# A change to a kernel

A Trainium2 kernel in raw Bass. Each change is traced through the code before it is run; then its result is given, and at the end why.

## The inputs

From the reference program:

~~~python
kernel_name = 'mk_flamingo_gated_d4_seqx_r8_2cd954'
~~~

The reference program's inputs, by name, type and shape:

~~~text
x: float32 [32, 64, 256]
ctx_2048: float32 [32, 64, 256]
mask_BxS2_bk0: bool [32, 64]
g_xattn: float32 [4]
g_ffn: float32 [4]
L0_ffn_gate_w: float32 [8, 256]
L0_ffn_w1: float32 [8, 256, 176]
L0_ffn_w3: float32 [8, 256, 176]
L0_ffn_w2: float32 [8, 176, 256]
L0_ffn_sw1: float32 [256, 352]
L0_ffn_sw3: float32 [256, 352]
L0_ffn_sw2: float32 [352, 256]
L1_xattn_Wq: float32 [256, 256]
L1_xattn_Wg: float32 [256, 256]
L1_xattn_bg: float32 [256]
L1_xattn_Wkv: float32 [512, 256]
L1_xattn_Wo: float32 [256, 256]
L1_ffn_router_w: float32 [8, 256]
L1_ffn_gate_w: float32 [8, 512, 256]
L1_ffn_up_w: float32 [8, 512, 256]
L1_ffn_down_w: float32 [8, 256, 512]
L2_xattn_Wq: float32 [256, 256]
L2_xattn_Wk: float32 [64, 256]
L2_xattn_Wv: float32 [64, 256]
L2_xattn_Wfc: float32 [256, 256]
L2_xattn_bfc: float32 [256]
L2_ffn_W1: float32 [7, 256, 256]
L2_ffn_Wg: float32 [7, 256, 256]
L2_ffn_W2: float32 [7, 256, 256]
L2_ffn_Ws1: float32 [256, 256]
L2_ffn_Wsg: float32 [256, 256]
L2_ffn_Ws2: float32 [256, 256]
L2_ffn_gate_w: float32 [256, 7]
L2_ffn_gate_b: float32 [7]
L2_ffn_biases: float32 [7]
L3_xattn_decay: float32 []
L3_xattn_W_in: float32 [256, 256]
L3_xattn_b_in: float32 [256]
L3_xattn_W_out: float32 [256, 256]
L3_xattn_b_out: float32 [256]
L3_xattn_gamma: float32 [256]
L3_xattn_beta: float32 [256]
L3_ffn_w1: float32 [1024, 256]
L3_ffn_w2: float32 [256, 1024]
~~~

## The kernel

This version passes the check below. Parts that the changes do not touch are left out, as marked.

~~~python
from contextlib import ExitStack
import numpy as np
import concourse.bass as bass
from concourse import mybir
ACT = mybir.ActivationFunctionType
ALU = mybir.AluOpType
AX = mybir.AxisListType
F32 = mybir.dt.float32
F32R = mybir.dt.float32r
BF16 = mybir.dt.bfloat16
F16 = mybir.dt.float16
I32 = mybir.dt.int32
# ... lines 13 to 15 left out
P = 128
D = 256
DC = D // P
BATCH, SEQ = 32, 64
TOK = BATCH * SEQ
# ... lines 21 to 38 left out
def build_program(nc, io):
    ctx = ExitStack()
    with ctx:
# ... lines 42 to 48 left out
        ident = sb("ident", [P, P])
# ... lines 50 to 76 left out
        bank = [ctx.enter_context(nc.psum_tensor(f"bank{i}", [P, 512], F32)) for i in range(8)]
        def over(name, base, at, shape, dt=F32):
# ... lines 79 to 115 left out
        def hold(eng, s, value):
            eng.wait_ge(s, value)
            eng.sem_inc(passed, 1)
        def linker(eng, s, base=0):
# ... lines 120 to 273 left out
        RING = 4
        ctx_here = sems("ctx_here", "0 1 2 3")
        RING_LOADS = 16 * TILES // RING
        def inside(t):
            return not isinstance(t, int) or 0 <= t < TILES
# ... lines 279 to 289 left out
        def layer0_attention(before, done):
# ... lines 291 to 297 left out
            score, prob, probT = lay(2, P), lay(2, P), lay(2, P)
            neg_max, total, inv, scale = lay(2), lay(RING), lay(2), lay(2)
# ... lines 300 to 305 left out
            SOFT = 3
            IN, SCORE, TURN, OUT = bank[0:2], bank[2:4], bank[4:6], bank[6:8]
# ... lines 308 to 357 left out
            def vector(dve):
# ... lines 359 to 374 left out
                def step(t, k):
# ... lines 376 to 396 left out
                    if inside(t - 2):
                        dve.wait_ge(s.out, t - 1)
                        hold(dve, s.sums, t * 2 - 2)
                        dve.scalar_tensor_tensor(x_tile(t - 2), OUT[j][:, 0:D], scale[:, j:j + 1], x_tile(t - 2), ALU.mult, ALU.add).then_inc(done, 1)
# ... lines 401 to 411 left out
            def tensor(pe):
                tensor_in(pe, 0, 0)
                def step(t, k):
# ... lines 415 to 424 left out
                    if inside(t - 1):
                        hold(pe, s.exp, t)
                        pe.transpose(TURN[1 - j][:, 0:P], prob[:, 1 - j, :], ident[:, :]).then_inc(s.probT_ps, 1)
                    if inside(t - 2):
# ... lines 429 to 431 left out
                        pe.matmul(OUT[j][:, 0:D], probT[:, j, :], flat(context[:, ds(t - 2, 1), :]), start=True, stop=True).then_inc(s.out, 1)
                over_tiles(pe, step)
            return sync, gpsimd, scalar, vector, tensor
        route_sems = sems("route", "loaded zeroed w_tp w logits_ps logitsT turned_ps kept chain soft exp")
        route_counts = [(0, 0)]
        def make_router(name, use, lay, scratch, lead, experts, top, gate, w_rows, dram_w, dram_b=None, dram_bias=None, lean=False):
            r = Names()
            r.loaded, r.zeroed, r.w_tp, r.w, r.logits_ps, r.logitsT, r.turned_ps, r.kept, r.chain, r.soft, r.exp = route_sems
# ... lines 440 to 446 left out
            if not lean:
                prob, key = lay(TILES, E), lay(TILES, E)
                small, inv = lay(TILES), lay(TILES)
# ... lines 450 to 520 left out
            def scalar_last(act):
                act.wait_ge(r.soft, use + 1)
                act.activation(prob, r.logits, ACT.Exp).then_inc(r.exp, 1)
# ... lines 524 to 539 left out
            def vector_prob(dve):
                link = links[0]
                dve.wait_ge(r.exp, use + 1)
# ... lines 543 to 559 left out
            def vector_shares(dve):
# ... lines 561 to 564 left out
                dve.tensor_scalar(r.shares[:, lead:lead + E, :].rearrange("p e t -> p t e"), prob, gate, None, ALU.mult).then_inc(r.chain, 1)
# ... lines 566 to 605 left out
        def gated_experts(name, sublayer, split, turn, gate, before, done, experts, top, router_args, chunks, outputs, groups, load, up_width, down_chunks, more_steps=()):
# ... lines 607 to 620 left out
            NC = len(chunks)
            UNITS = BLOCKS * NC
# ... lines 623 to 651 left out
            def gpsimd(pool):
                if was.groups == 0:
                    pool.sem_inc(s.raw_free, 1)
                pool.wait_ge(*before)
# ... lines 656 to 735 left out
            def vector(dve):
                dve.wait_ge(*before)
# ... lines 738 to 746 left out
                dve.sem_inc(done, TILES)
# ... lines 748 to 789 left out
            def tensor(pe):
                pe.wait_ge(*before)
# ... lines 792 to 797 left out
                def group(n, slot):
                    tensor_group(pe, n, slot)
                    pe.wait_ge(s.down, was.units + (n + 1) * UNITS + 2)
# ... lines 801 to 804 left out
        whole_sems = sems("whole", "raw size total chain ternary tern shifted w_tp w up relu once prod peak pair rate turned "
                            "wholeT down acc")
        tern_raw = sems("tern_raw", "0 1 2")
        def make_ternary():
            w = Names()
            E, I = 8, 512
# ... lines 811 to 916 left out
        IN_RING, OUT_RING, AHEAD_IN = 7, 4, 4
        ROW = D + 2
# ... lines 919 to 934 left out
        def make_sorter(E, K, NT, EACH, use, gate, router, small, lay, p, rows, columns, biased, everywhere=False):
# ... lines 936 to 948 left out
            prob, key = (lay(TILES, E), lay(TILES, E)) if biased else (None, logits)
# ... lines 950 to 968 left out
            def vector_choose(dve):
                link = links[0]
                dve.wait_ge(router.kept, router.all_kept)
                if biased:
# ... lines 973 to 975 left out
                    dve.wait_ge(router.exp, use + 1)
# ... lines 977 to 994 left out
                if not biased:
                    dve.tensor_tensor(ex[:, 1:K, :], peak[:, 1:K, :], peak[:, 0:1, :].to_broadcast([P, K - 1, TILES]), ALU.subtract).then_inc(router.soft, 1)
            def vector_pay(dve):
# ... lines 998 to 1003 left out
                else:
                    dve.wait_ge(router.exp, use + 1)
# ... lines 1006 to 1031 left out
            def vector_hot(dve, k):
                dve.tensor_tensor(rows[k], counting[:, :].unsqueeze(1).to_broadcast([P, TILES, P]),
                                  low[:, k, :].unsqueeze(2).to_broadcast([P, TILES, P]), ALU.is_equal).then_inc(p.hot, 1)
# ... lines 1035 to 1038 left out
                dve.tensor_tensor(columns[k][:, :, 1, :], columns[k][:, :, 0, :],
                                  counting[:, k * TILES:(k + 1) * TILES].unsqueeze(2).to_broadcast(n), ALU.mult).then_inc(p.hot, 1)
# ... lines 1041 to 1107 left out
        def make_sorted_rows(name, E, K):
            g = Names()
            g.K, g.NT = K, K * TILES + E - 1
            g.sorted = nc.dram_tensor(name + "_sorted", (g.NT * P, ROW), F32, kind="Internal").ap()
            g.tokens = nc.dram_tensor(name + "_tokens", (TOK, D), F32, kind="Internal").ap()
            g.outputs = nc.dram_tensor(name + "_outputs", (K * TOK + g.NT * P, D), F32, kind="Internal").ap()
# ... lines 1114 to 1133 left out
        def clear_sync(sp, g):
            rows = g.sorted.rearrange("(j p) w -> p j w", p=P)
            sp.wait_ge(made, 6)
            sp.dma_start(rows[:, :, 0:D], clear_row[:, :].unsqueeze(1).to_broadcast([P, g.NT, D])).then_inc(cleared, 16)
            sp.dma_start(rows[:, :, D:ROW], clear_place[:, 0:g.NT, :]).then_inc(cleared, 16)
        def sorted_experts(name, sublayer, split, turn, gate, before, done, g, experts, top, inner, shared_inner, router_args, at,
                           load_shared, load_routed, steps_at, beside):
            E, K, I, SI, NT = experts, top, inner, shared_inner, g.NT
# ... lines 1142 to 1145 left out
            NC = len(chunks)
            UNITS = BLOCKS * NC
# ... lines 1148 to 1193 left out
            got = over(name + "_got", work_at, -2048, [P, IN_RING, ROW])
# ... lines 1195 to 1219 left out
            def high_there(eng, e):
                if e in ON_VECTOR:
                    eng.wait_ge(p.hi_late, e - ON_VECTOR[0] + 1)
                else:
                    eng.wait_ge(p.hi, e + 1 - len([x for x in ON_VECTOR if x < e]))
            def staged(eng, e):
                eng.wait_ge(p.stage[e % STAGES], 16 * load_routed.count * (e // STAGES + 1))
# ... lines 1227 to 1244 left out
            def sync(sp):
# ... lines 1246 to 1267 left out
                for t in range(TILES):
                    if t >= LINES:
                        sp.wait_ge(sent[t % LINES], sent_up_to(t - LINES))
                    rows = g.tokens[t * P:(t + 1) * P, :].unsqueeze(1).to_broadcast([P, K, D])
                    sp.dma_start(lines[t % LINES][:, :, 0:D], rows).then_inc(p.rows[t % LINES], 16)
                for t in range(TILES - LINES, TILES):
                    sp.wait_ge(sent[t % LINES], sent_up_to(t))
                for j in range(NT):
# ... lines 1276 to 1280 left out
                    sp.dma_start(got[:, j % IN_RING, :], g.sorted[j * P:(j + 1) * P, :]).then_inc(s.here[j % AHEAD_IN], 16)
# ... lines 1282 to 1284 left out
                rows = g.outputs[0:K * TOK, :].rearrange("(k t p) d -> t p k d", k=K, p=P)
                for t in range(TILES):
                    if t >= OUT_RING:
                        sp.wait_ge(s.acc, t - OUT_RING + 1)
                    sp.dma_start(y_back[:, t % OUT_RING, :, :], rows[t]).then_inc(s.back[t % OUT_RING], 16)
                beside.behind_sync(sp)
            def gpsimd(pool):
                pool.wait_ge(*before)
# ... lines 1293 to 1319 left out
                for t in range(TILES):
# ... lines 1321 to 1323 left out
                    pool.wait_ge(p.rows[t % LINES], 16 * (t // LINES + 1))
# ... lines 1325 to 1334 left out
                for t in range(TILES):
                    pool.wait_ge(s.back[t % OUT_RING], 16 * (t // OUT_RING + 1))
                    for k in range(1, K):
                        if k > 1:
                            pool.wait_ge(s.pair, t * (K - 1) + k - 1)
                        pool.tensor_tensor(y_back[:, t % OUT_RING, 0, :], y_back[:, t % OUT_RING, 0, :], y_back[:, t % OUT_RING, k, :],
                                           ALU.add).then_inc(s.pair, 1)
# ... lines 1342 to 1344 left out
            def scalar(act):
                act.wait_ge(*before)
# ... lines 1347 to 1363 left out
                for u in range(UNITS):
# ... lines 1365 to 1367 left out
                    if u == 0:
                        act.wait_ge(router.soft, split + 1)
                        act.activation(ex[:, 1:K, :], ex[:, 1:K, :], ACT.Exp).then_inc(router.exp, 1)
# ... lines 1371 to 1376 left out
                for j in range(NT + 2):
# ... lines 1378 to 1390 left out
                    if j >= 2:
# ... lines 1392 to 1395 left out
                        act.activation(y_out[:, i % OUT_RING, :], bank[6 + i % 2][:, 0:D], ACT.Copy,
                                       scale=got[:, i % IN_RING, D + 1:D + 2]).then_inc(s.out, 1)
# ... lines 1398 to 1407 left out
            def vector_choose(dve):
# ... lines 1409 to 1426 left out
                dve.tensor_tensor(ex[:, 1:K, :], peak[:, 1:K, :], peak[:, 0:1, :].to_broadcast([P, K - 1, TILES]), ALU.subtract).then_inc(router.soft, 1)
            def vector_pay(dve):
                link = links[0]
                dve.wait_ge(router.exp, split + 1)
# ... lines 1431 to 1467 left out
            def vector(dve):
                dve.wait_ge(*before)
# ... lines 1470 to 1513 left out
                for t in range(TILES + 1):
                    if t < TILES:
                        dve.wait_ge(s.pair, (t + 1) * (K - 1))
# ... lines 1517 to 1520 left out
                dve.sem_inc(done, TILES)
# ... lines 1522 to 1567 left out
            def tensor(pe):
                pe.wait_ge(*before)
# ... lines 1570 to 1635 left out
        def layer0_experts(before, done):
# ... lines 1637 to 1654 left out
            def lines(name):
                rows = over(name + "_lines", work_at, -2048, [P, 3, 2, ROW])
# ... lines 1657 to 1678 left out
        def layer1_attention(before, done):
            HEADS = 16
            HD = D // HEADS
            HC = P // HD
            AUG = P + HC
# ... lines 1684 to 1692 left out
            attended, attendedT = lay(2, D), lay(2, D)
# ... lines 1694 to 1706 left out
            IN, KEYQ, VAL, SUM, NUM, OUT = bank[0], bank[1], bank[2], (bank[3], bank[4]), bank[5], bank[6]
# ... lines 1708 to 1711 left out
            def sync(sp):
                sp.wait_ge(*before)
# ... lines 1714 to 1725 left out
            def gpsimd(pool):
# ... lines 1727 to 1729 left out
                for half, (base, sign) in enumerate(((0, 1), (HD - 1, -1))):
                    if half:
                        pool.wait_ge(s.mask, 3)
                    pool.affine_select(out=v, in_=v, compare_op=ALU.is_ge, fill=0.0, base=base,
                                       pattern=[[-sign * HD, HC], [0, HD]], channel_multiplier=sign).then_inc(s.mask, 1)
                    pool.affine_select(out=head_mask[:, P:AUG], in_=head_mask[:, P:AUG], compare_op=ALU.is_ge, fill=0.0, base=base,
                                       pattern=[[-sign * HD, HC]], channel_multiplier=sign).then_inc(s.mask, 1)
                pool.wait_ge(*before)
                pool.sem_clear(early.range)
                norm.gpsimd_stats(pool)
            def scalar_in(act, t, k):
                act.wait_ge(s.in_ps, t + 1)
                act.activation(flat(inT[:, k % 2]), IN[:, :], ACT.Copy).then_inc(s.inT, 1)
            def scalar(act):
# ... lines 1744 to 1749 left out
                def step(t, k):
                    j = k % 2
                    if inside(t - 2):
                        act.wait_ge(s.attT_ps, t - 1)
                        act.activation(attendedT[:, j, :], OUT[:, 0:D], ACT.Copy).then_inc(s.attT, 1)
# ... lines 1755 to 1770 left out
            def vector(dve):
                dve.wait_ge(*before)
                norm.vector_means(dve)
                dve.memset(values[:, :, :, P:AUG].rearrange("p j c h -> p (j c) h"), 1.0).then_inc(s.ones, 1)
# ... lines 1775 to 1777 left out
                def step(t, k):
# ... lines 1779 to 1787 left out
                    if inside(t - 1):
                        dve.wait_ge(s.sum_ps, t)
                        for b in range(2):
                            dve.tensor_tensor(summary[:, 1 - j, b], SUM[b][:, 0:DC * AUG].rearrange("p (c a) -> p c a", c=DC),
                                              head_mask[:, :].unsqueeze(1).to_broadcast([P, DC, AUG]), ALU.mult).then_inc(s.sum, 1)
                    if inside(t - 2):
                        dve.wait_ge(s.out, t - 1)
                        dve.scalar_tensor_tensor(x_tile(t - 2), OUT[:, D:2 * D], gates[:, 1:2], x_tile(t - 2), ALU.mult, ALU.add).then_inc(done, 1)
# ... lines 1796 to 1798 left out
                    if inside(t - 1):
                        dve.wait_ge(s.num, t)
                        got = NUM[:, 0:DC * AUG].rearrange("p (c a) -> p c a", c=DC)
                        dve.tensor_scalar(den[:, 1 - j, :].rearrange("p (c h) -> p c h", c=DC), got[:, :, P:AUG], EPS, 2.0, ALU.add, ALU.mult).then_inc(s.den, 1)
                        dve.wait_ge(s.gate, t)
                        dve.scalar_tensor_tensor(scaled[:, 1 - j, :].rearrange("p (c e) -> p c e", c=DC), gate[:, 1 - j, :].rearrange("p (c e) -> p c e", c=DC),
                                                 1.0, got[:, :, 0:P], ALU.add, ALU.mult).then_inc(s.den, 1)
                        hold(dve, s.den, t * 3 - 1)
                        dve.reciprocal(per_den[:, 1 - j, :], den[:, 1 - j, :]).then_inc(s.den, 1)
                        dve.wait_ge(s.den, t * 3)
                        dve.tensor_tensor(attended[:, 1 - j, :].rearrange("p (h e) -> p h e", h=HEADS), scaled[:, 1 - j, :].rearrange("p (h e) -> p h e", h=HEADS),
                                          per_den[:, 1 - j, :].unsqueeze(2).to_broadcast([P, HEADS, HD]), ALU.mult).then_inc(s.att, 1)
# ... lines 1811 to 1825 left out
            def tensor(pe):
                pe.wait_ge(*before)
# ... lines 1828 to 1838 left out
                def step(t, k):
# ... lines 1840 to 1842 left out
                    if inside(t - 1):
# ... lines 1844 to 1846 left out
                        for b in range(2):
                            rows = slice(b * SEQ, (b + 1) * SEQ)
# ... lines 1849 to 1869 left out
                    if inside(t - 1):
                        hold(pe, s.sum, t * 2)
                        for b in range(2):
                            rows = slice(b * SEQ, (b + 1) * SEQ)
# ... lines 1874 to 1884 left out
                    if inside(t - 1):
# ... lines 1886 to 1890 left out
                        tp.then_inc(s.attT_ps, 1)
                every_tile(pe, step)
            return sync, gpsimd, scalar, vector, tensor
        quant_sems = sems("quant", "chain scale shifted tp turned")
        def make_quant(use, lay, scratch, dst):
            n = Names()
            n.chain, n.scale, n.shifted, n.tp, n.turned = quant_sems
# ... lines 1898 to 1900 left out
            shifted = scratch.rearrange("p (j k d) -> p j k d", j=2, k=BT)
            def vector(dve, norm, i, tiles):
# ... lines 1903 to 1909 left out
                dve.reciprocal(rate[:, block], n.step[:, block]).then_inc(n.scale, 1)
# ... lines 1911 to 1913 left out
                for k in range(BT):
                    dve.tensor_scalar(shifted[:, i % 2, k, :], tiles[:, k, :], rate[:, i * BT + k:i * BT + k + 1], MAGIC,
                                      ALU.mult, ALU.add).then_inc(n.shifted, 1)
            def tensor(pe, i):
                pe.wait_ge(n.shifted, (n.first + i) * BT + BT)
# ... lines 1919 to 1932 left out
        def layer1_experts(before, done):
            E, K, I = 8, 2, 512
# ... lines 1935 to 1937 left out
            ROW = D // 2 + 1
            GATE, UP, DOWN = 0, 1, 2
            FIRST_ROWS, LEAD = 8, 14
            tokens = nc.dram_tensor("f1_tokens", (TOK, ROW), F32, kind="Internal").ap()
            outputs = nc.dram_tensor("f1_outputs", (K * TOK + NT * P, D), F32, kind="Internal").ap()
# ... lines 1943 to 1956 left out
            PAIRS = (NT + 1) // 2
# ... lines 1958 to 1963 left out
            got = over("f1_got", work_at, 0, [P, NT, ROW])
# ... lines 1965 to 1967 left out
            rows = [over(f"f1_rows{k}", work_at, 8448 + k * TILES * P // 2, [P, TILES, P], F16)[:, :, :] for k in range(K)]
# ... lines 1969 to 1976 left out
            shifted = over("f1_shifted", xhi_at, 4352, [P, 2, I])
# ... lines 1978 to 2005 left out
            def gpsimd(pool):
                pool.wait_ge(*before)
# ... lines 2008 to 2056 left out
            def scalar_shift(act, j):
# ... lines 2058 to 2060 left out
                act.activation(shifted[:, j % 2, :], prod[:, j % 4, :], ACT.Copy, scale=rate[:, j:j + 1], bias=MAGIC).then_inc(s.shifted, 1)
# ... lines 2062 to 2066 left out
            def scalar_out(act, j):
                act.wait_ge(s.down, j + 1)
                act.wait_ge(s.pair, j // 2 + 1)
# ... lines 2070 to 2072 left out
            def scalar(act):
                act.wait_ge(*before)
# ... lines 2075 to 2084 left out
                for q in range(3 * E):
                    scalar_weights(act, q)
                    if q == 5:
                        act.wait_ge(router.soft, 2)
                        act.activation(sorter.ex[:, 1:K, :], sorter.ex[:, 1:K, :], ACT.Exp).then_inc(router.exp, 1)
# ... lines 2090 to 2110 left out
            def vector_rows(dve, i):
# ... lines 2112 to 2116 left out
                link(dve.reciprocal(rate_x[:, tiles], step[:, tiles]))
# ... lines 2118 to 2127 left out
            def vector_scales(dve):
# ... lines 2129 to 2134 left out
                link(dve.tensor_tensor(one_hot, sorter.expert_of.unsqueeze(2).to_broadcast(n), counting[:, 0:E].unsqueeze(1).to_broadcast(n), ALU.is_equal))
                for per_expert, per_tile in ((cube, of_cube), (cube_down, of_down)):
                    link(dve.tensor_tensor(sorter.ended, one_hot, per_expert.unsqueeze(1).to_broadcast(n), ALU.mult))
                    link(dve.tensor_reduce(per_tile, sorter.ended, AX.X, ALU.add))
            def vector_quad(dve, link, j):
# ... lines 2140 to 2143 left out
                link(dve.reciprocal(least[:, four], factor[:, four]))
                link(dve.tensor_scalar(least[:, four], least[:, four], QUANT_EPS / 127, None, ALU.mult))
                link(dve.tensor_tensor(out_factor[:, four], got_step3[:, four], of_down[:, four], ALU.mult))
            def vector_tile(dve, link, j):
# ... lines 2148 to 2153 left out
                if j >= 4:
                    dve.wait_ge(s.shifted, j - 3)
# ... lines 2156 to 2160 left out
                if j % 2 or j + 1 == NT:
# ... lines 2162 to 2164 left out
                    dve.reciprocal(rate[:, two], unit[:, two]).then_inc(s.rate, 1)
                    dve.tensor_tensor(out_scale[:, two], unit[:, two], out_factor[:, two], ALU.mult).then_inc(s.pair, 1)
            def vector(dve):
                dve.wait_ge(*before)
# ... lines 2169 to 2191 left out
                dve.sem_inc(done, TILES)
# ... lines 2193 to 2207 left out
            def tensor_in(pe, j):
# ... lines 2209 to 2211 left out
                for c in range(DC):
                    tp = pe.transpose(bank[0][:, 0:P].bitcast(BF16)[:, c * P:(c + 1) * P], got[:, j, 0:D // 2].bitcast(BF16)[:, c * P:(c + 1) * P], identb[:, :])
# ... lines 2214 to 2222 left out
            def tensor_turn(pe, j):
                pe.wait_ge(s.shifted, j + 1)
                if j >= 2:
                    pe.wait_ge(s.wholeT, j - 1)
                for c in range(IC):
                    tp = pe.transpose(bank[5 + j % 2][:, c * P:(c + 1) * P], shifted[:, j % 2, c * P:(c + 1) * P], ident[:, :])
# ... lines 2229 to 2238 left out
            def tensor(pe):
                pe.wait_ge(*before)
# ... lines 2241 to 2272 left out
                    if 3 <= j + 3 < NT:
                        tensor_in(pe, j + 3)
            return sync, gpsimd, scalar, vector, tensor
        def layer2_attention(before, done):
            HEADS, GROUPS, HD = 32, 8, 8
            GD = GROUPS * HD
            PAIRS = HEADS // GROUPS // 2
            UNITS = BATCH * PAIRS
            QB = 4
            PARTS = BATCH // QB
            PT = QB * SEQ // P
            SLOTS = 2 * QB
            ROUND = SLOTS * PAIRS
            SC = GROUPS * SEQ // P
            AUG = 16
            lay = Layout()
            wqT, wkT, wvT, wfT = lay(DC, 2, P), lay(DC, P), lay(DC, GD), lay(2, D)
            xT, cT = lay(DC, QB * SEQ), lay(DC, QB, 2, SEQ)
            qT = lay(SLOTS, 2 * SEQ)
            kT = lay(QB, SEQ)
# ... lines 2293 to 2300 stand in the diff
            norm = make_norm(4)
            s = Names()
            (
                s.fold, s.group, s.ones, s.bias, s.biased, s.ctx_ps, s.cT, s.x_ps, s.xT, s.kv_ps, s.kT,
                s.vblk, s.q_ps, s.qT, s.kblk, s.score, s.top, s.shifted, s.exp, s.probT_ps, s.probT, s.readT_ps, s.readT, s.read, s.inv, s.att, s.attT_ps,
                s.attT, s.out
            ) = late.of("fold group ones bias biased ctx_ps cT x_ps xT kv_ps kT vblk q_ps qT kblk score top "
                     "shifted exp probT_ps probT readT_ps readT read inv att attT_ps attT out")
            was = count_weights(loaded=16 * 5, turned=1, ready=2 * DC + 4)
            raw = over("a2_raw", work_at, ternary.slot_at[0], [P, 9 * D])
            raw_q, raw_f = raw[:, 0:2 * D].rearrange("p (a k) -> p a k", a=2), raw[:, 2 * D:4 * D].rearrange("p (a k) -> p a k", a=2)
# ... lines 2312 to 2327 stand in the diff
            PART = QB * PAIRS
            BATCH_U, TILE_U = PAIRS, 2 * PAIRS
            def early_sync(sp):
                sp.wait_ge(whole_used.tern_signal, whole_used.tern)
                sp.dma_start(raw_q, io["L2_xattn_Wq"].rearrange("(a p) k -> p a k", p=P)).then_inc(weight.loaded, 16)
                sp.dma_start(raw_f, io["L2_xattn_Wfc"].rearrange("(a p) k -> p a k", p=P)).then_inc(weight.loaded, 16)
                sp.dma_start(raw_k[0:GD, :], io["L2_xattn_Wk"]).then_inc(weight.loaded, 16)
                sp.dma_start(raw_v[0:GD, :], io["L2_xattn_Wv"]).then_inc(weight.loaded, 16)
                sp.dma_start(raw_b, io["L2_xattn_bfc"].partition_broadcast(P)).then_inc(weight.loaded, 16)
                tiles = io["ctx_2048"].rearrange("b s d -> (b s) d").rearrange("(t p) d -> t p d", p=P)
                for k in range(RING):
                    sp.dma_start(ctx_in[:, k, :], tiles[k]).then_inc(ctx_here[k], 16)
            def early_vector(dve):
                dve.memset(vblk.rearrange("p b c a -> p (b c a)"), 0.0).then_inc(s.ones, 1)
                dve.wait_ge(s.ones, 1)
                for half in range(2):
                    rows = slice(half * SEQ, (half + 1) * SEQ)
                    dve.memset(vblk[rows, :, :, half * AUG + HD], 1.0).then_inc(s.ones, 1)
                dve.wait_ge(weight.loaded, was.loaded + 16 * 5)
                dve.tensor_scalar(bias, raw_b, gates[:, 2:3], None, ALU.mult).then_inc(s.bias, 1)
            layer2_early.sync, layer2_early.vector = early_sync, early_vector
            def sync(sp):
                tiles = io["ctx_2048"].rearrange("b s d -> (b s) d").rearrange("(t p) d -> t p d", p=P)
                with sp.Fori(1, TILES // RING) as i:
# ... lines 2352 to 2354 left out
            def gpsimd(pool):
# ... lines 2356 to 2358 left out
                pool.affine_select(out=flat_band, in_=flat_band, compare_op=ALU.is_ge, fill=0.0, base=0,
                                   pattern=[[-HD, 2 * GROUPS]], channel_multiplier=1).then_inc(s.group, 1)
                pool.wait_ge(s.group, 2)
                pool.affine_select(out=flat_band, in_=flat_band, compare_op=ALU.is_ge, fill=0.0, base=HD - 1,
                                   pattern=[[HD, 2 * GROUPS]], channel_multiplier=-1).then_inc(s.group, 1)
# ... lines 2364 to 2371 left out
                def keys(h):
                    n = [P, GROUPS, SEQ]
                    for b in range(QB):
                        pool.wait_ge(s.kT, h + 1)
                        if not isinstance(h, int) or h:
                            pool.wait_ge(s.score, h * QB + b - QB + 1)
                        pool.tensor_tensor(kblk[:, b], kT[:, b, :].unsqueeze(1).to_broadcast(n), in_group.unsqueeze(2).to_broadcast(n),
                                           ALU.mult).then_inc(s.kblk, 1)
                keys(0)
                pool.wait_ge(*before)
# ... lines 2382 to 2385 left out
                with pool.Fori(1, PARTS) as h:
                    biased(h)
                    keys(h)
            def scalar_context(act, h, at):
                act.wait_ge(s.ctx_ps, h + 1)
                for c in range(DC):
                    got = IN[:, c * QB * SEQ:(c + 1) * QB * SEQ].rearrange("p (b t) -> p b t", b=QB)
                    act.activation(cT[:, c], got.unsqueeze(2).to_broadcast([P, QB, 2, SEQ]), ACT.Copy).then_inc(s.cT, 1)
            def scalar_tokens(act, h, at):
                act.wait_ge(s.x_ps, h + 1)
                act.activation(flat(xT), IN[:, :], ACT.Copy).then_inc(s.xT, 1)
            def scalar_keys(act, h, at):
                act.wait_ge(s.kv_ps, h + 1)
                if not isinstance(h, int) or h:
                    act.wait_ge(s.kblk, h * QB)
                act.activation(flat(kT), IN[:, 0:QB * SEQ], ACT.Copy).then_inc(s.kT, 1)
                got = IN[:, QB * SEQ:].rearrange("p (b c g d) -> p b c g d", b=QB, c=SC, g=2)
                for half in range(2):
                    rows = slice(half * SEQ, (half + 1) * SEQ)
                    act.activation(vblk[rows, at * QB:(at + 1) * QB, :, half * AUG:half * AUG + HD], got[rows, :, :, half, :], ACT.Copy).then_inc(s.vblk, 1)
            def scalar_queries(act, h, at):
                act.wait_ge(s.q_ps, h + 1)
                act.activation(qT[:, at * QB:(at + 1) * QB, :].rearrange("p b (m t) -> p m b t", m=2),
                               IN[:, :].rearrange("p (m b t) -> p m b t", m=2, b=QB), ACT.Copy).then_inc(s.qT, 1)
            scalar_stages = (scalar_context, scalar_tokens, scalar_keys, scalar_queries)
            def scalar(act):
                act.wait_ge(weight.loaded, was.loaded + 16 * 5)
                for a in range(DC):
                    cols = raw_f[:, a, :].rearrange("p (g q m d) -> p m q g d", g=GROUPS, q=PAIRS, m=2)
                    for m in range(2):
                        act.activation(fold_f[:, a, m, :].rearrange("p (q g d) -> p q g d", q=PAIRS, g=GROUPS), cols[:, m], ACT.Copy).then_inc(s.fold, 1)
                act.wait_ge(weight.turned, was.turned + 1)
                for c in range(DC):
                    cols = bank[0][:, c * D:(c + 1) * D].rearrange("p (g q m d) -> p m q g d", g=GROUPS, q=PAIRS, m=2)
                    for m in range(2):
                        act.activation(wqT[:, c, m, :].rearrange("p (q g d) -> p q g d", q=PAIRS, g=GROUPS), cols[:, m], ACT.Copy).then_inc(weight.ready, 1)
                act.activation(flat(wfT), bank[1][:, :], ACT.Copy).then_inc(weight.ready, 1)
                for half in range(2):
                    act.activation(wkT[:, :, half * GD:(half + 1) * GD], bank[2][:, 0:DC * GD].rearrange("p (c k) -> p c k", c=DC), ACT.Copy).then_inc(weight.ready, 1)
                act.activation(flat(wvT), bank[2][:, DC * GD:2 * DC * GD], ACT.Copy).then_inc(weight.ready, 1)
                act.wait_ge(s.ones, 3)
                for stage in (scalar_context, scalar_keys, scalar_tokens, scalar_queries):
                    stage(act, 0, 0)
                def step(i, x):
# ... lines 2430 to 2447 stand in the diff
            def vector(dve):
                dve.wait_ge(*before)
                norm.vector_means(dve)
                for t in range(PT):
                    vector_norm(dve, t, t)
                def step(i, x):
                    if x % PART == 0 and inside(i, x + PART, UNITS):
                        for e in range(PT):
# ... lines 2456 to 2462 stand in the diff
                        if not isinstance(i, int) or x >= 2:
# ... lines 2464 to 2480 stand in the diff
                        hold(dve, done, before[1] + t + 1)
                        next_stat(dve, t)
                over_units(dve, step, 10)
            def tensor_context(pe, h, at):
                if not isinstance(h, int) or h:
                    hold(pe, s.qT, h)
                for e in range(PT):
                    k = at * PT + e
                    hold(pe, ctx_here[k], RING_LOADS + h * 8 - at * 8 + 16)
                for c in range(DC):
                    for e in range(PT):
                        tp = pe.transpose(IN[:, (c * PT + e) * P:(c * PT + e + 1) * P], ctx_in[:, at * PT + e, c * P:(c + 1) * P], ident[:, :])
                tp.then_inc(s.ctx_ps, 1)
            def tensor_tokens(pe, h, at):
                hold(pe, norm.xn, norm.first * BT + h * PT + PT)
                if isinstance(h, int) and h == 0:
                    pe.wait_ge(s.kT, 1)
                    pe.wait_ge(s.vblk, 2)
                else:
                    hold(pe, s.cT, h * DC + DC)
                for c in range(DC):
                    for e in range(PT):
                        tp = pe.transpose(IN[:, (c * PT + e) * P:(c * PT + e + 1) * P], xn[:, at * PT + e, c * P:(c + 1) * P], ident[:, :])
                tp.then_inc(s.x_ps, 1)
            def tensor_keys(pe, h, at):
                if isinstance(h, int) and h == 0:
# ... lines 2507 to 2509 left out
                for c in range(DC):
                    pe.matmul(IN[:, 0:QB * SEQ], wkT[:, c, :], cT[:, c, :, 0, :], start=c == 0, stop=c == DC - 1)
                for b in range(QB):
                    for c in range(DC):
                        to = QB * SEQ + b * GD
                        mm = pe.matmul(IN[:, to:to + GD], cT[:, c, b].rearrange("p h t -> p (h t)"), wvT[:, c, :], start=c == 0, stop=c == DC - 1)
                mm.then_inc(s.kv_ps, 1)
            def tensor_queries(pe, h, at):
                if isinstance(h, int) and h == 0:
                    pe.wait_ge(s.xT, 1)
                else:
                    hold(pe, s.vblk, h * 2 + 2)
                for m in range(2):
                    for c in range(DC):
                        mm = pe.matmul(IN[:, m * QB * SEQ:(m + 1) * QB * SEQ], wqT[:, c, m, :], xT[:, c, :], start=c == 0, stop=c == DC - 1)
                mm.then_inc(s.q_ps, 1)
            tensor_stages = (tensor_context, tensor_tokens, tensor_keys, tensor_queries)
            def tensor_scores(pe, i, x):
                slot = x // PAIRS % SLOTS
# ... lines 2529 to 2539 stand in the diff
                pe.wait_ge(s.fold, 2 * DC)
                for c in range(DC):
                    for a in range(DC):
                        pe.transpose(bank[0][:, c * D + a * P:c * D + (a + 1) * P], raw_q[:, a, c * P:(c + 1) * P], ident[:, :])
                for m in range(2):
                    for a in range(DC):
                        pe.transpose(bank[1][:, m * D + a * P:m * D + (a + 1) * P], fold_f[:, a, m, :], ident[:, :])
                for j, w in enumerate((raw_k, raw_v)):
                    for c in range(DC):
                        at = (j * DC + c) * GD
                        tp = pe.transpose(bank[2][:, at:at + GD], w[0:GD, c * P:(c + 1) * P], ident[0:GD, 0:GD])
                tp.then_inc(weight.turned, 1)
# ... lines 2552 to 2593 stand in the diff
                            mm = pe.matmul(OUT[:, 2 * P:2 * P + D], attendedT[:, m].rearrange("p b t -> p (b t)"), wfT[:, m, :], start=m == 0, stop=m == 1)
                        mm.then_inc(s.out, 1)
                    if x % PART < 4 and inside(i, x + PART, UNITS):
                        tensor_stages[x % PART](pe, nth(i, x, PART) + 1, (x // PART + 1) % 2)
                over_units(pe, step, 10)
            return sync, gpsimd, scalar, vector, tensor
        def layer2_experts(before, done):
            EXPERTS = 7
            def load(sp, n, raw_up, raw_down, signal):
                for mat, (routed, shared) in enumerate((("L2_ffn_W1", "L2_ffn_Ws1"), ("L2_ffn_Wg", "L2_ffn_Wsg"), ("L2_ffn_W2", "L2_ffn_Ws2"))):
                    w = io[shared] if isinstance(n, int) and n == 0 else io[routed][ds(n - 1, 1)].rearrange("o a b -> (o a) b")
                    sp.dma_start(raw_down if mat == 2 else raw_up[:, mat], w.rearrange("(c p) h -> p c h", p=P)).then_inc(signal, 16)
            load.count = 3
            return gated_experts("f2", 5, 2, 2, gates[:, 6:7], before, done, EXPERTS, 3,
                                 (False, io["L2_ffn_gate_w"], io["L2_ffn_gate_b"], io["L2_ffn_biases"]),
                                 chunks=[(0, P), (P, P)], outputs=[[(0, 0, P)], [(0, 0, P)]], groups=EXPERTS + 1,
                                 load=load, up_width=2 * P, down_chunks=2)
        def make_whole_weights():
            w = Names()
            I = 1024
            IC = I // P
            MAT = I * D // P
# ... lines 2616 to 2641 left out
            def vector(dve):
# ... lines 2643 to 2645 left out
                link(dve.reciprocal(per_mean, w.mean))
# ... lines 2647 to 2669 left out
        def layer3_attention(before, done):
# ... lines 2671 to 2708 left out
            def gpsimd(pool):
                pool.wait_ge(*before)
# ... lines 2711 to 2713 left out
                pool.affine_select(out=at, in_=at, compare_op=ALU.not_equal, fill=1.0, base=0,
                                   pattern=[[2, TILES], [1, 2], [0, SEQ]], channel_multiplier=-1).then_inc(s.masks, 1)
                norm.gpsimd_stats(pool)
                pool.wait_ge(s.affine, 3)
                def block(i):
                    hold(pool, s.normed, i * BT + BT)
                    tiles = X[:, ds(i * BT, BT), :]
                    pool.tensor_tensor(tiles, tiles, offset.unsqueeze(1).to_broadcast([P, BT, D]), ALU.add).then_inc(s.offset, 1)
# ... lines 2722 to 2749 left out
            def vector(dve):
                dve.wait_ge(*before)
# ... lines 2752 to 2772 left out
                def outputs(i):
# ... lines 2774 to 2779 left out
                    for k in range(BT):
                        t = i * BT + k
                        dve.wait_ge(s.scaled, t + 1)
                        dve.scalar_tensor_tensor(X[:, t, :], scaled[:, i % 2, k, :], rstd[:, t:t + 1], X[:, t, :], ALU.mult, ALU.add).then_inc(done, 1)
                    for k in range(BT):
                        dve.wait_ge(done, before[1] + i * BT + k + 1)
# ... lines 2786 to 2794 left out
            def tensor(pe):
                pe.wait_ge(*before)
# ... lines 2797 to 2839 left out
        def layer3_experts(before, done):
            I = 1024
# ... lines 2842 to 2850 left out
            hidden, shifted, wholeT = lay(2, I), lay(2, I), lay(2, I, dt=BF16)
# ... lines 2852 to 2871 left out
            def scalar_norm(act, i):
                act.wait_ge(s.chain, was.chain + weights.CHAIN + i + 1)
                if i >= 2:
                    act.wait_ge(quant.shifted, (quant.first + i - 1) * BT)
# ... lines 2876 to 2883 left out
            def scalar_gelu(act, T, k):
                act.wait_ge(s.up, was.up + T + 1)
                act.wait_ge(s.shifted, was.shifted + T - 1)
# ... lines 2887 to 2893 left out
            def vector_peak(dve, T, k):
# ... lines 2895 to 2898 left out
                dve.tensor_scalar(unit[:, j], peak[:, j], QUANT_EPS, 1.0 / 127, ALU.max, ALU.mult).then_inc(s.pair, 1)
            def vector_shift(dve, T, k):
                j = slice(k % 2, k % 2 + 1)
                hold(dve, s.pair, was.pair + T * 2 + 1)
                dve.reciprocal(rate[:, j], unit[:, j]).then_inc(s.rate, 1)
                dve.tensor_scalar(out_scale[:, k % BT:k % BT + 1], unit[:, j], out_factor, None, ALU.mult).then_inc(s.pair, 1)
                dve.wait_ge(s.rate, was.rate + T + 1)
                hold(dve, s.turned, was.turned + T - 1)
                dve.tensor_scalar(shifted[:, k % 2, :], hidden[:, k % 2, :], rate[:, j], MAGIC, ALU.mult, ALU.add).then_inc(s.shifted, 1)
            def vector_back(dve, T, k):
                dve.wait_ge(s.down, was.down + T + 1)
                dve.wait_ge(s.pair, was.pair + T * 2 + 2)
# ... lines 2911 to 2954 left out
            def vector(dve):
                dve.wait_ge(*before)
# ... lines 2957 to 2978 left out
                dve.sem_inc(done, TILES)
# ... lines 2980 to 2998 left out
        done = sem("done")
# ... lines 3000 to 3057 left out
~~~

## The check

Each version is built for the chip and then run in the instruction-level simulator with its race detector on. The run must end, and the outputs must be finite and agree with the reference within bounds. A version can fail by a data race, a semaphore race, a deadlock, NaN or inf, wrong values, a read of memory that it has not written, or a refusal by the build. The simulator fills memory that was never written with NaN and refuses most reads of bytes that still belong to an earlier tile.

## Change 1, to the kernel above

~~~diff
--- before.py
+++ after.py
@@ -2293,8 +2293,8 @@
             kblk = lay(QB, GROUPS, SEQ)
             vblk = lay(SLOTS, SC, 2 * AUG)
             score, prob, probT = lay(2, GROUPS * SEQ), lay(2, GROUPS * SEQ), lay(2, GROUPS * SEQ)
-            top, inv = lay(2, GROUPS), lay(2, PAIRS, GROUPS)
-            attended, attendedT = lay(2, PAIRS, GD), lay(2, 2, SEQ)
+            top, inv = lay(2, GROUPS), lay(2 * PAIRS, GROUPS)
+            attended, attendedT = lay(2, PAIRS * GD), lay(2, 2, SEQ)
             band, in_group = lay(2, GROUPS), lay(GROUPS)
             readT = lay(2, PAIRS * P)
             bias = lay(D)
@@ -2312,16 +2312,16 @@
             raw_k, raw_v = raw[:, 4 * D:5 * D], raw[:, 5 * D:6 * D]
             fold_f = raw[:, 6 * D:8 * D].rearrange("p (a m k) -> p a m k", a=DC, m=2)
             raw_b = raw[:, 8 * D:9 * D]
-            SOFT, IN, TURN, READ, OUT = (bank[0], bank[1]), bank[2], (bank[3], bank[4]), (bank[5], bank[6]), bank[7]
+            SOFT, IN, TURN, READ, OUT = (bank[0], bank[1], bank[4], bank[6]), bank[2], bank[3], bank[5], bank[7]
             def inside(i, x, units):
                 return not isinstance(i, int) or 0 <= x < units
             def over_units(eng, step, last):
-                for x in range(ROUND // 2):
+                for x in range(ROUND):
                     step(0, x)
-                with eng.Fori(0, UNITS // ROUND - 1) as i:
-                    for x in range(ROUND // 2, ROUND + ROUND // 2):
+                with eng.Fori(0, UNITS // ROUND - 2) as i:
+                    for x in range(ROUND, 2 * ROUND):
                         step(i, x)
-                for x in range(UNITS - ROUND // 2, UNITS + last):
+                for x in range(UNITS - ROUND, UNITS + last):
                     step(0, x)
             def nth(i, x, per):
                 return i * (ROUND // per) + x // per
@@ -2430,18 +2430,17 @@
                     if inside(i, x, UNITS):
                         act.wait_ge(s.shifted, i * ROUND + x + 1)
                         act.activation(prob[:, x % 2, :], score[:, x % 2, :], ACT.Exp, scale=HD ** -0.5).then_inc(s.exp, 1)
-                    if x % 2 == 1 and inside(i, x - 3, UNITS):
-                        B = nth(i, x - 3, BATCH_U)
-                        act.wait_ge(s.readT_ps, B + 1)
-                        act.activation(readT[:, (x - 3) // 2 % 2, :], READ[(x - 3) // 2 % 2][:, 0:PAIRS * P], ACT.Copy).then_inc(s.readT, 1)
                     if inside(i, x - 1, UNITS):
                         act.wait_ge(s.probT_ps, i * ROUND + x)
-                        act.activation(probT[:, (x - 1) % 2, :], TURN[(x - 1) % 2][:, :], ACT.Copy).then_inc(s.probT, 1)
-                    if x % 4 == 3 and inside(i, x - 7, UNITS):
-                        act.wait_ge(s.attT_ps, nth(i, x - 7, TILE_U) + 1)
+                        act.activation(probT[:, (x - 1) % 2, :], TURN[:, :], ACT.Copy).then_inc(s.probT, 1)
+                    if x % 4 == 0 and inside(i, x - 8, UNITS):
+                        act.wait_ge(s.attT_ps, nth(i, x - 8, TILE_U) + 1)
                         act.activation(attendedT, OUT[:, 0:2 * P].rearrange("p (b m t) -> p m b t", b=2, m=2), ACT.Copy).then_inc(s.attT, 1)
                     if 1 <= x % PART <= 4 and inside(i, x + PART, UNITS):
                         scalar_stages[x % PART - 1](act, nth(i, x, PART) + 1, (x // PART + 1) % 2)
+                    if x % 2 == 0 and inside(i, x - 2, UNITS):
+                        act.wait_ge(s.readT_ps, nth(i, x - 2, BATCH_U) + 1)
+                        act.activation(readT[:, (x - 2) // 2 % 2, :], READ[:, 0:PAIRS * P], ACT.Copy).then_inc(s.readT, 1)
                 over_units(act, step, 9)
             def vector_norm(dve, t, k):
                 norm.vector_tile(dve, t, k, xn[:, k, :])
@@ -2456,7 +2455,7 @@
                             vector_norm(dve, (nth(i, x, PART) + 1) * PT + e, (x // PART + 1) % 2 * PT + e)
                     if inside(i, x, UNITS):
                         U = i * ROUND + x
-                        got = SOFT[x % 2][:, :].rearrange("p (g k) -> p g k", g=GROUPS)
+                        got = SOFT[x % 4][:, :].rearrange("p (g k) -> p g k", g=GROUPS)
                         dve.wait_ge(s.score, nth(i, x, BATCH_U) + 1)
                         dve.tensor_reduce(top[:, x % 2, :], got, AX.X, ALU.max).then_inc(s.top, 1)
                         dve.wait_ge(s.top, U + 1)
@@ -2464,17 +2463,16 @@
                             dve.wait_ge(s.exp, U - 1)
                         dve.tensor_tensor(score[:, x % 2, :].rearrange("p (g k) -> p g k", g=GROUPS), got,
                                           top[:, x % 2, :].unsqueeze(2).to_broadcast([P, GROUPS, SEQ]), ALU.subtract).then_inc(s.shifted, 1)
-                    if x % 2 == 0 and inside(i, x - 4, UNITS):
-                        B = nth(i, x - 4, BATCH_U)
-                        j = (x - 4) // 2 % 2
-                        got = READ[j][:, PAIRS * P:].rearrange("p (m g a) -> p m g a", m=PAIRS, g=GROUPS)
-                        hold(dve, s.read, B + 1)
-                        dve.reciprocal(inv[:, j], got[:, :, :, HD]).then_inc(s.inv, 1)
-                        dve.wait_ge(s.inv, B + 1)
-                        dve.tensor_tensor(attended[:, j].rearrange("p m (g d) -> p m g d", g=GROUPS), got[:, :, :, 0:HD],
-                                          inv[:, j].unsqueeze(3).to_broadcast([P, PAIRS, GROUPS, HD]), ALU.mult).then_inc(s.att, 1)
-                    if x % 4 == 1 and inside(i, x - 9, UNITS):
-                        t = nth(i, x - 9, TILE_U)
+                    if x % 4 == 0 and inside(i, x - 8, UNITS):
+                        t = nth(i, x - 8, TILE_U)
+                        got = OUT[:, :].rearrange("p (m g a) -> p m g a", m=2 * PAIRS, g=GROUPS)
+                        hold(dve, s.read, t + 1)
+                        dve.reciprocal(inv, got[:, :, :, HD]).then_inc(s.inv, 1)
+                        dve.wait_ge(s.inv, t + 1)
+                        dve.tensor_tensor(attended.rearrange("p b (m g d) -> p (b m) g d", m=PAIRS, g=GROUPS), got[:, :, :, 0:HD],
+                                          inv.unsqueeze(3).to_broadcast([P, 2 * PAIRS, GROUPS, HD]), ALU.mult).then_inc(s.att, 1)
+                    if x % 4 == 2 and inside(i, x - 10, UNITS):
+                        t = nth(i, x - 10, TILE_U)
                         dve.wait_ge(s.out, t + 1)
                         dve.wait_ge(s.biased, t + 1)
                         dve.scalar_tensor_tensor(x_tile(t), OUT[:, 2 * P:2 * P + D], gates[:, 2:3], x_tile(t), ALU.mult, ALU.add).then_inc(done, 1)
@@ -2529,11 +2527,11 @@
                 if x % PART == 0:
                     hold(pe, s.qT, nth(i, x, PART) + 1)
                 hold(pe, s.kblk, nth(i, x, BATCH_U) + 1)
-                if not isinstance(i, int) or x >= 2:
-                    hold(pe, s.shifted, i * ROUND + x)
+                if not isinstance(i, int) or x >= 4:
+                    hold(pe, s.shifted, i * ROUND + x - 2)
                 for pair in range(PAIRS):
                     rows = slice(pair * GD, (pair + 1) * GD)
-                    mm = pe.matmul(SOFT[pair][:, :], qT[rows, slot, :], kblk[rows, slot % QB].rearrange("p g k -> p (g k)"),
+                    mm = pe.matmul(SOFT[x % 4 + pair][:, :], qT[rows, slot, :], kblk[rows, slot % QB].rearrange("p g k -> p (g k)"),
                                    start=True, stop=True)
                 mm.then_inc(s.score, 1)
             def tensor(pe):
@@ -2552,42 +2550,42 @@
                 pe.wait_ge(weight.ready, was.ready + 2 * DC + 4)
                 for stage in (tensor_context, tensor_keys, tensor_tokens, tensor_queries):
                     stage(pe, 0, 0)
-                tensor_scores(pe, 0, 0)
+                for x in (0, 2):
+                    tensor_scores(pe, 0, x)
                 def step(i, x):
-                    if x % 2 == 0 and inside(i, x + 2, UNITS):
-                        tensor_scores(pe, i, x + 2)
-                    if inside(i, x, UNITS):
-                        hold(pe, s.exp, i * ROUND + x + 1)
-                        for c in range(SC):
-                            tp = pe.transpose(TURN[x % 2][:, c * P:(c + 1) * P], prob[:, x % 2, c * P:(c + 1) * P], ident[:, :])
-                        tp.then_inc(s.probT_ps, 1)
                     if inside(i, x - 1, UNITS):
                         slot, pair = (x - 1) // PAIRS % SLOTS, (x - 1) % PAIRS
                         B = nth(i, x - 1, BATCH_U)
                         hold(pe, s.probT, i * ROUND + x)
-                        if pair == 0 and (not isinstance(B, int) or B >= 2):
-                            hold(pe, s.att, B - 1)
+                        if pair == 0 and (not isinstance(B, int) or B):
+                            hold(pe, s.readT, B)
                         for c in range(SC):
-                            mm = pe.matmul(READ[slot % 2][c * 2 * AUG:(c + 1) * 2 * AUG, pair * P:(pair + 1) * P], vblk[:, slot, c, :],
+                            mm = pe.matmul(READ[c * 2 * AUG:(c + 1) * 2 * AUG, pair * P:(pair + 1) * P], vblk[:, slot, c, :],
                                            probT[:, (x - 1) % 2, c * P:(c + 1) * P], start=True, stop=True, skip_group_check=True)
                         if pair == PAIRS - 1:
                             mm.then_inc(s.readT_ps, 1)
-                    if x % 2 == 1 and inside(i, x - 3, UNITS):
-                        j = (x - 3) // 2 % 2
-                        hold(pe, s.readT, nth(i, x - 3, BATCH_U) + 1)
-                        for m in range(PAIRS):
-                            at = (PAIRS + m) * P
-                            tp = pe.transpose(READ[j][:, at:at + P], readT[:, j, m * P:(m + 1) * P], ident[:, :])
+                    if inside(i, x, UNITS):
+                        hold(pe, s.exp, i * ROUND + x + 1)
+                        for c in range(SC):
+                            tp = pe.transpose(TURN[:, c * P:(c + 1) * P], prob[:, x % 2, c * P:(c + 1) * P], ident[:, :])
+                        tp.then_inc(s.probT_ps, 1)
+                    if x % 2 == 1 and inside(i, x + 3, UNITS):
+                        tensor_scores(pe, i, x + 3)
+                    if x % 4 == 1 and inside(i, x - 5, UNITS):
+                        t = nth(i, x - 5, TILE_U)
+                        hold(pe, s.readT, 2 * nth(i, x - 5, TILE_U) + 2)
+                        if not isinstance(t, int) or t:
+                            hold(pe, done, before[1] + t)
+                        for j in range(2):
+                            for m in range(PAIRS):
+                                at = (j * PAIRS + m) * P
+                                tp = pe.transpose(OUT[:, at:at + P], readT[:, j, m * P:(m + 1) * P], ident[:, :])
                         tp.then_inc(s.read, 1)
-                    if x % 2 == 1 and inside(i, x - 5, UNITS):
-                        B = nth(i, x - 5, BATCH_U)
-                        j = (x - 5) // 2 % 2
-                        hold(pe, s.att, B + 1)
-                        if j == 0 and (not isinstance(B, int) or B):
-                            hold(pe, done, before[1] + nth(i, x - 5, TILE_U))
-                        tp = pe.transpose(OUT[:, j * P:(j + 1) * P], attended[:, j].rearrange("p m k -> p (m k)"), ident[:, :])
-                        if j:
-                            tp.then_inc(s.attT_ps, 1)
+                    if x % 4 == 3 and inside(i, x - 7, UNITS):
+                        hold(pe, s.att, nth(i, x - 7, TILE_U) + 1)
+                        for j in range(2):
+                            tp = pe.transpose(OUT[:, j * P:(j + 1) * P], attended[:, j], ident[:, :])
+                        tp.then_inc(s.attT_ps, 1)
                     if x % 4 == 0 and inside(i, x - 8, UNITS):
                         hold(pe, s.attT, nth(i, x - 8, TILE_U) + 1)
                         for m in range(2):
~~~

### Trace

1. The hunks, in order.
 - `inv` becomes `lay(2 * PAIRS, GROUPS)` and `attended` becomes `lay(2, PAIRS * GD)`.
 - `SOFT` takes banks 0, 1, 4, 6. `TURN` is bank 3 alone, `READ` is bank 5 alone, and `OUT` stays bank 7.
 - `over_units` unrolls 16 units, loops `UNITS // ROUND - 2` times over x = 16..31, then runs the tail.
 - ScalarE: the `readT` copy moves to even x with x - 2, after the stages. `attendedT` moves to x % 4 == 0 with x - 8.
 - VectorE: `SOFT[x % 4]`. `inv` and `attended` are made once per tile from `OUT`. The output add moves to x - 10.
 - TensorE: scores go three steps ahead with `shifted` at x - 2. READ goes ahead of TURN. Transposes of `readT` go to OUT at x - 5, attended transposes at x - 7.

2. Shapes. PAIRS = 2, GROUPS = 8, GD = 64, UNITS = 64, ROUND = 16. `inv` holds 4*8 = 32 elements, before 2*2*8 = 32. `attended` holds 2*128 = 256 both times, so the space is equal. The view `"p b (m g d) -> p (b m) g d"` merges b (step 128) with m (step 64, count 2), which is regular. `OUT` viewed as 4 x 8 x 16 is 512 fp32, one bank. The multiply has three free dimensions and only one PSUM input, which the Trainium skill's PSUM page permits.

3. Loop coverage. The prefix runs 0..15. The loop at i = 0, 1 covers 16..31 and 32..47. The tail runs from 48 to 72 (ScalarE) or 73 (VectorE, TensorE). The last tile t = 15 needs x = 65, 67, 68, 68 and 70 for its five parts, all inside. `readT` of batch 31 is at x = 64. `nth` at x - 8 in the loop starts from 8, so no index is negative. Parities survive because 16 is a multiple of 4 and 8. `2 * nth(...)` puts the integer on the left of a loop expression; whether the expression type takes that is not printed, though `before[1] + t` already puts an integer on the left for addition.

4. SOFT. Scores 0 and 2 are issued before the steps; step 1 issues 4, step 3 issues 6, step 59 issues 62. Is a bank rewritten while VectorE reads it? Scores(x) write the banks last used by units x - 4 and x - 3. `hold(pe, s.shifted, i * ROUND + x - 2)` means units 0..x-3 are subtracted: for x = 4 the count 2 covers units 0 and 1. The max read is earlier, closed by the `s.top` wait. x is even, so `x % 4 + pair` is at most 3.

5. First use of banks 4 and 6. Scores(2) follows scores(0), which held `s.qT` 1. That value descends from `xT` and `xn`, normalised by VectorE after `dve.wait_ge(*before)`. The previous sublayer is over by then. Banks 0 and 1 were emptied before `weight.ready`.

6. TURN with one bank. Unit x is transposed into it at step x, and the copy of unit x - 1 must be finished. The same step first does `hold(pe, s.probT, i * ROUND + x)`, which counts unit x - 1. At x = 5 the value is 5, units 0..4. For `probT`, ScalarE overwrites the half of unit x - 3 after `probT_ps` reaches x; that transpose is behind the READ matmul of unit x - 2, and MATMULs complete in program order (the Trainium skill's TensorE page). For `prob`, exp(x) follows the wait `probT_ps` >= x - 1 of the step before, which covers unit x - 2.

7. READ with one bank. Batch B starts at step 2B + 1 and holds `readT` >= B, so batch B - 1 was copied. Pair 1 comes at step 2B + 2 and raises `readT_ps`; only then does ScalarE read. Each matmul is start and stop alone, so no accumulation can be cleared.

8. `readT` halves. Batch 2t + 2 overwrites half 0 at ScalarE step 4t + 6, after `readT_ps` >= 2t + 3 from TensorE step 4t + 6. The transposes that read half 0 stand in step 4t + 5, earlier on the queue. Closed.

9. OUT, tile t. TensorE step 4t + 5 holds `readT` >= 2t + 2 (the second batch is copied at ScalarE step 4t + 4) and, for t >= 1, `done` at `before[1] + t`. It fills all 512 columns and raises `read`. VectorE step 4t + 8 reads them. TensorE step 4t + 7 holds `att` >= t + 1 before it overwrites columns 0..255. ScalarE step 4t + 8 copies those. TensorE step 4t + 8 holds `attT` before writing columns 256..511, and VectorE step 4t + 10 reads them. The next refill, step 4t + 9, waits for that `done`. Every engine pair on bank 7 is ordered, which matters because the PSUM page makes any overlap an error. The two accumulating matmuls are adjacent, so no `first_mm` falls between them.

10. Single `inv` and `attended`. The next tile's writes follow `read` >= t + 2, issued after the attended transposes of tile t and after `done` for t. `s.inv` is waited before the multiply.

11. Deadlock: does TensorE step 4t + 7 wait on something behind itself? It needs VectorE step 4t + 8. That step first does unit 4t + 8, whose score came from TensorE step 4t + 5 and whose `s.exp` wait is 4t + 7, that is exp(4t + 6). ScalarE reaches exp(4t + 6) after its step 4t + 5, which needs TensorE step 4t + 4. No cycle.

12. TensorE step 4t + 5 needs `done` of t - 1, at VectorE step 4t + 6. That needs the score from step 4t + 3, exp(4t + 4), and `out` from TensorE step 4t + 4. Exp(4t + 4) stands first in its ScalarE step, and the step before needs TensorE step 4t + 3 at most. The `biased` wait is met by Pool; the body of `biased` is left out.

13. ScalarE's new order. At x = 8h + 2 the token stage precedes `readT` and waits for `x_ps` of TensorE step 8h + 1. That step needs `readT` >= 4h, batch 4h - 1, copied at ScalarE step 8h. At x = 8h + 4 the query stage waits for TensorE step 8h + 3, which needs `readT` >= 4h + 1, copied at step 8h + 2, and `att` from VectorE step 8h + 4, which needs nothing of ScalarE past exp(8h + 2). Both close.

14. Scores(8h + 8) now come at step 8h + 5. They hold `qT` from ScalarE step 8h + 4 and `kblk` from Pool, which needs `kT` of ScalarE step 8h + 3 and, for b = 0, `score` >= 4h + 1. Step 8h + 3 has already issued score 4h + 4, so b = 3 is also free. `qT` and `vblk` halves are rewritten only after `q_ps` or `kv_ps`, which stand behind the last readers on TensorE.

15. Values. Column order in OUT is (batch, pair, group, a), where a = HD is the ones column, as in the old READ half. `attended[:, j]` is the same 128 columns as before. `attendedT` still reads b, m, t from 256 columns.

16. No fault was found. The riskiest access is the refill of bank 7 at step 4t + 5, closed by `hold(pe, done, before[1] + t)`. What remains open is `biased` and the left multiplication. The forecast is a pass.

Verdict before the run: it passes the check (chance of passing: 88 in 100).

### Result

The version passed the check. It also gave the right result on a Trainium2 chip.

## Why change 1 passed

A near version failed with a data race:

~~~text
PsumBankConflict: PSUM bank conflict (core 0): DVE READ(bank5) and the earlier PE WRITE(bank5) both use PSUM bank 5, partitions 0-31, and nothing orders them: the earlier instruction is PE instruction #2539 and engine DVE is only synchronized with PE instructions through #2534.
Prior Instruction I-16201 :  PE Matmult out=[dt.float32@bank5_set+384:[[512, 32], [1, 128]]] in=[dt.float32@work_set+9856:[[19600, 128], [1, 128]], dt.float32@work_set+6400:[[19600, 128], [1, 32]]] start_tensor_calc=True stop_tensor_calc=True tile_size=(128, 32) tile_position=(0, 0) 
[cut]
~~~

From that version to this one (the hunks that bear on the fault; one other is left out):

~~~diff
--- before.py
+++ after.py
@@ -2431,17 +2431,15 @@
                         act.wait_ge(s.shifted, i * ROUND + x + 1)
                         act.activation(prob[:, x % 2, :], score[:, x % 2, :], ACT.Exp, scale=HD ** -0.5).then_inc(s.exp, 1)
-                    if x % 2 == 1 and inside(i, x - 3, UNITS):
-                        B = nth(i, x - 3, BATCH_U)
-                        act.wait_ge(s.readT_ps, B + 1)
-                        j = (x - 3) // 2 % 2
-                        act.activation(readT[:, j, :], READ[:, j * PAIRS * P:(j + 1) * PAIRS * P], ACT.Copy).then_inc(s.readT, 1)
                     if inside(i, x - 1, UNITS):
                         act.wait_ge(s.probT_ps, i * ROUND + x)
                         act.activation(probT[:, (x - 1) % 2, :], TURN[:, :], ACT.Copy).then_inc(s.probT, 1)
-                    if x % 4 == 2 and inside(i, x - 10, UNITS):
-                        act.wait_ge(s.attT_ps, nth(i, x - 10, TILE_U) + 1)
+                    if x % 4 == 0 and inside(i, x - 8, UNITS):
+                        act.wait_ge(s.attT_ps, nth(i, x - 8, TILE_U) + 1)
                         act.activation(attendedT, OUT[:, 0:2 * P].rearrange("p (b m t) -> p m b t", b=2, m=2), ACT.Copy).then_inc(s.attT, 1)
                     if 1 <= x % PART <= 4 and inside(i, x + PART, UNITS):
                         scalar_stages[x % PART - 1](act, nth(i, x, PART) + 1, (x // PART + 1) % 2)
+                    if x % 2 == 0 and inside(i, x - 2, UNITS):
+                        act.wait_ge(s.readT_ps, nth(i, x - 2, BATCH_U) + 1)
+                        act.activation(readT[:, (x - 2) // 2 % 2, :], READ[:, 0:PAIRS * P], ACT.Copy).then_inc(s.readT, 1)
                 over_units(act, step, 9)
             def vector_norm(dve, t, k):
@@ -2466,15 +2464,14 @@
                         dve.tensor_tensor(score[:, x % 2, :].rearrange("p (g k) -> p g k", g=GROUPS), got,
                                           top[:, x % 2, :].unsqueeze(2).to_broadcast([P, GROUPS, SEQ]), ALU.subtract).then_inc(s.shifted, 1)
-                    if x % 2 == 0 and inside(i, x - 6, UNITS):
-                        B = nth(i, x - 6, BATCH_U)
-                        j = (x - 6) // 2 % 2
-                        got = READ[:, j * PAIRS * P:(j + 1) * PAIRS * P].rearrange("p (m g a) -> p m g a", m=PAIRS, g=GROUPS)
-                        hold(dve, s.read, B + 1)
-                        dve.reciprocal(inv[:, j], got[:, :, :, HD]).then_inc(s.inv, 1)
-                        dve.wait_ge(s.inv, B + 1)
-                        dve.tensor_tensor(attended[:, j].rearrange("p m (g d) -> p m g d", g=GROUPS), got[:, :, :, 0:HD],
-                                          inv[:, j].unsqueeze(3).to_broadcast([P, PAIRS, GROUPS, HD]), ALU.mult).then_inc(s.att, 1)
-                    if x % 4 == 1 and inside(i, x - 13, UNITS):
-                        t = nth(i, x - 13, TILE_U)
+                    if x % 4 == 0 and inside(i, x - 8, UNITS):
+                        t = nth(i, x - 8, TILE_U)
+                        got = OUT[:, :].rearrange("p (m g a) -> p m g a", m=2 * PAIRS, g=GROUPS)
+                        hold(dve, s.read, t + 1)
+                        dve.reciprocal(inv, got[:, :, :, HD]).then_inc(s.inv, 1)
+                        dve.wait_ge(s.inv, t + 1)
+                        dve.tensor_tensor(attended.rearrange("p b (m g d) -> p (b m) g d", m=PAIRS, g=GROUPS), got[:, :, :, 0:HD],
+                                          inv.unsqueeze(3).to_broadcast([P, 2 * PAIRS, GROUPS, HD]), ALU.mult).then_inc(s.att, 1)
+                    if x % 4 == 2 and inside(i, x - 10, UNITS):
+                        t = nth(i, x - 10, TILE_U)
                         dve.wait_ge(s.out, t + 1)
                         dve.wait_ge(s.biased, t + 1)
@@ -2561,9 +2558,8 @@
                         B = nth(i, x - 1, BATCH_U)
                         hold(pe, s.probT, i * ROUND + x)
-                        if pair == 0 and (not isinstance(B, int) or B >= 2):
-                            hold(pe, s.att, B - 1)
+                        if pair == 0 and (not isinstance(B, int) or B):
+                            hold(pe, s.readT, B)
                         for c in range(SC):
-                            at = (slot % 2 * PAIRS + pair) * P
-                            mm = pe.matmul(READ[c * 2 * AUG:(c + 1) * 2 * AUG, at:at + P], vblk[:, slot, c, :],
+                            mm = pe.matmul(READ[c * 2 * AUG:(c + 1) * 2 * AUG, pair * P:(pair + 1) * P], vblk[:, slot, c, :],
                                            probT[:, (x - 1) % 2, c * P:(c + 1) * P], start=True, stop=True, skip_group_check=True)
                         if pair == PAIRS - 1:
@@ -2576,25 +2572,21 @@
                     if x % 2 == 1 and inside(i, x + 3, UNITS):
                         tensor_scores(pe, i, x + 3)
-                    if x % 2 == 1 and inside(i, x - 7, UNITS):
-                        B = nth(i, x - 7, BATCH_U)
-                        j = (x - 7) // 2 % 2
-                        hold(pe, s.att, B + 1)
-                        if j == 0 and (not isinstance(B, int) or B):
-                            hold(pe, s.attT, nth(i, x - 7, TILE_U))
-                        tp = pe.transpose(OUT[:, j * P:(j + 1) * P], attended[:, j].rearrange("p m k -> p (m k)"), ident[:, :])
-                        if j:
-                            tp.then_inc(s.attT_ps, 1)
-                    if x % 2 == 1 and inside(i, x - 3, UNITS):
-                        j = (x - 3) // 2 % 2
-                        hold(pe, s.readT, nth(i, x - 3, BATCH_U) + 1)
-                        for m in range(PAIRS):
-                            at = (j * PAIRS + m) * P
-                            tp = pe.transpose(READ[:, at:at + P], readT[:, j, m * P:(m + 1) * P], ident[:, :])
-                        tp.then_inc(s.read, 1)
-                    if x % 4 == 0 and inside(i, x - 12, UNITS):
-                        t = nth(i, x - 12, TILE_U)
-                        hold(pe, s.attT, t + 1)
+                    if x % 4 == 1 and inside(i, x - 5, UNITS):
+                        t = nth(i, x - 5, TILE_U)
+                        hold(pe, s.readT, 2 * nth(i, x - 5, TILE_U) + 2)
                         if not isinstance(t, int) or t:
                             hold(pe, done, before[1] + t)
+                        for j in range(2):
+                            for m in range(PAIRS):
+                                at = (j * PAIRS + m) * P
+                                tp = pe.transpose(OUT[:, at:at + P], readT[:, j, m * P:(m + 1) * P], ident[:, :])
+                        tp.then_inc(s.read, 1)
+                    if x % 4 == 3 and inside(i, x - 7, UNITS):
+                        hold(pe, s.att, nth(i, x - 7, TILE_U) + 1)
+                        for j in range(2):
+                            tp = pe.transpose(OUT[:, j * P:(j + 1) * P], attended[:, j], ident[:, :])
+                        tp.then_inc(s.attT_ps, 1)
+                    if x % 4 == 0 and inside(i, x - 8, UNITS):
+                        hold(pe, s.attT, nth(i, x - 8, TILE_U) + 1)
                         for m in range(2):
                             mm = pe.matmul(OUT[:, 2 * P:2 * P + D], attendedT[:, m].rearrange("p b t -> p (b t)"), wfT[:, m, :], start=m == 0, stop=m == 1)
~~~

The likeliest break was bank 5, `READ`, once both batches shared one bank. The message shows it in the near version. There VectorE read each batch's attention out of `READ`, and TensorE was held only by `hold(pe, s.att, B - 1)`, which covers batches up to B - 2. The blamed write lies at +384, which is `(slot % 2 * PAIRS + pair) * P` with odd slot and pair 1. It comes one step after the transposes of batch B - 1 raise `s.read`, so VectorE may read the other half meanwhile. That the read is of batch B - 1 is likely: the message names only "DVE READ(bank5)". The columns are disjoint, but the Trainium skill's PSUM page says any two engines on one bank and quadrant collide.

In this version VectorE never touches bank 5 in `layer2_attention`. `READ` holds one batch, only ScalarE reads it, and `hold(pe, s.readT, B)` waits until batch B - 1 is copied out. The turned result goes to `OUT`, bank 7, a tile at a time. Before the refill `hold(pe, done, before[1] + t)` waits for VectorE's last read. Inside the tile `s.read`, `s.att`, `s.attT_ps`, `s.attT` and `s.out` pass the bank from engine to engine.

The trace in hindsight. The forecast was right. Step 7 (bank 5) and step 9 (bank 7) decided it, and both recount correctly.

One false count, harmless: step 3 says "for its five parts". Tile 15 has six, at x = 65, 67, 68, 68, 68 and 70, because VectorE's divide, ScalarE's copy and TensorE's last matmul all fall at 68. All stay within the tail.

The result settles step 3's doubt whether `2 * nth(...)` builds, and step 16's open `biased` wait, whose body is left out. Step 5 rested partly on the left-out norm code for the previous sublayer being over.

To carry over. When a change folds two PSUM buffers into halves of one bank, recheck every wait that guarded one half: it must now cover every other engine's access to the whole bank in those partitions, even at disjoint columns.
